# A change to a kernel

A Trainium2 kernel in raw Bass. Each change is traced through the code before it is run; then its result is given, and at the end why.

## The inputs

From the reference program:

~~~python
kernel_name = 'mk_gnn_preln_d1_gnn_r8_425aab'
_drawn_inputs = setup_inputs
def setup_inputs(seed: int=0):
    np.random.seed(seed)
    _w = jnp.asarray
    def _rec_inputs():
        import jax
        import jax.numpy as jnp
        _gk = jax.random.key(seed)
        x = -0.000202 + 1 * jax.random.normal(jax.random.fold_in(_gk, 1), (12500, 128), jnp.float32)
        _s = jax.random.randint(jax.random.fold_in(_gk, 2), (100000,), 0, 12500, jnp.int32)
        _d = jax.random.randint(jax.random.fold_in(_gk, 3), (100000,), 0, 12500, jnp.int32)
        _loop = jnp.arange(12500, dtype=jnp.int32)
        src = jnp.concatenate([_s, _d, _loop])
        dst = jnp.concatenate([_d, _s, _loop])
        _o = jnp.argsort(dst, stable=True)
        src = src[_o]
        dst = dst[_o]
        edge_attr_16 = 0.000254156 + 0.999948 * jax.random.normal(jax.random.fold_in(_gk, 11), (212500, 16), jnp.float32)
        return (x, src, dst, edge_attr_16)
    x, src, dst, edge_attr_16 = _rec_inputs()
    def _L0_gnn_setup():
        import jax, jax.numpy as jnp
        import numpy as np
        N, E = (6250, 100000)
        D, ED, L = (128, 16, 3)
        key = jax.random.key(seed)
        ks = jax.random.split(key, 16)
        inp = {'x': jax.random.normal(ks[0], (N, D), jnp.float32), 'edge_index': jax.random.randint(ks[1], (2, E), 0, N, jnp.int64), 'edge_attr': jax.random.normal(ks[2], (E, ED), jnp.float32), 'enc_w': jax.random.normal(ks[3], (D, D), jnp.float32) / np.sqrt(D), 'enc_b': jnp.zeros((D,), jnp.float32), 'edge_w': jax.random.normal(ks[4], (L, ED, D), jnp.float32) / np.sqrt(ED), 'edge_b': jnp.zeros((L, D), jnp.float32), 'mlp_w1': jax.random.normal(ks[5], (L, D, 2 * D), jnp.float32) / np.sqrt(D), 'mlp_b1': jnp.zeros((L, 2 * D), jnp.float32), 'mlp_w2': jax.random.normal(ks[6], (L, 2 * D, D), jnp.float32) / np.sqrt(2 * D), 'mlp_b2': jnp.zeros((L, D), jnp.float32), 'eps': jnp.zeros((L,), jnp.float32), 'out_w': jax.random.normal(ks[7], (D * (L + 1), D), jnp.float32) / np.sqrt(D * (L + 1)), 'out_b': jnp.zeros((D,), jnp.float32)}
        return inp
    _L0_gnn_all = _L0_gnn_setup()
    _L0_gnn_in = {k: v for k, v in _L0_gnn_all.items() if k in ('enc_w', 'enc_b', 'edge_w', 'edge_b', 'mlp_w1', 'mlp_b1', 'mlp_w2', 'mlp_b2', 'eps', 'out_w', 'out_b')}
    del _L0_gnn_all
    return {'x': x, 'src': src, 'dst': dst, 'edge_attr_16': edge_attr_16, 'L0_gnn_enc_w': _L0_gnn_in['enc_w'], 'L0_gnn_enc_b': _L0_gnn_in['enc_b'], 'L0_gnn_edge_w': _L0_gnn_in['edge_w'], 'L0_gnn_edge_b': _L0_gnn_in['edge_b'], 'L0_gnn_mlp_w1': _L0_gnn_in['mlp_w1'], 'L0_gnn_mlp_b1': _L0_gnn_in['mlp_b1'], 'L0_gnn_mlp_w2': _L0_gnn_in['mlp_w2'], 'L0_gnn_mlp_b2': _L0_gnn_in['mlp_b2'], 'L0_gnn_eps': _L0_gnn_in['eps'], 'L0_gnn_out_w': _L0_gnn_in['out_w'], 'L0_gnn_out_b': _L0_gnn_in['out_b']}
def setup_inputs(seed=0):
    import zlib
    import numpy as np
    out = dict(_drawn_inputs(seed))
    spreads = {'L0_gnn_enc_b': (0.0, 0.1),
     'L0_gnn_edge_b': (0.0, 0.1),
     'L0_gnn_mlp_b1': (0.0, 0.1),
     'L0_gnn_mlp_b2': (0.0, 0.1),
     'L0_gnn_eps': (0.0, 0.1),
     'L0_gnn_out_b': (0.0, 0.1)}
    factors = {}
    for name, (base, spread) in spreads.items():
        noise = np.random.default_rng([zlib.crc32(name.encode()), seed]).standard_normal(out[name].shape)
        drawn = base * np.exp(spread * noise) if base else spread * noise
        out[name] = jnp.asarray(drawn.astype(out[name].dtype))
    for name, factor in factors.items():
        out[name] = (out[name] * factor).astype(out[name].dtype)
    return out
~~~

## The kernel

This version passes the check below. Parts that the changes do not touch are left out, as marked.

~~~python
import concourse.bass as bass
from concourse import mybir
from contextlib import ExitStack
P = 128
D = 128
KE = 16
WIN = 64
TG = 4
EP = P
HB = 8
RING = 16
UT = 4
UC = UT * P
XP = 20
FIRST = 8
LAST = 2
EARLY = 64
NE_PS = 4
NA_PS = 2
AHEAD = 8
KEPT = 5
NTERM = 8
BATCH = 4
NHOT = 2 * BATCH
S0 = 32
N0 = 4
def gnn_kernel(nc, x_t, src_t, dst_t, dst_g, ea_t, enc_w, enc_b, edge_w, edge_b, w1, b1, w2, b2,
               eps, out_w, out_b, out, edges, nodes):
    f32, i32 = mybir.dt.float32, mybir.dt.int32
    ALU, ACT, AX = mybir.AluOpType, mybir.ActivationFunctionType, mybir.AxisListType
    NT = x_t.shape[1] // D
    NP = NT * P
    NI = NT // UT
    ND = (-(-nodes // P) - LAST) // UT
    NU = ND + 1
    NR = ND * UT + LAST
    NTR = -(-edges // EP)
    NG = -(-NTR // TG)
    GL = NTR - (NG - 1) * TG
    NFULL = (NG - 1) // RING
    REST = NG - NFULL * RING
    NTE = src_t.shape[1]
    NGP = NTE // TG
    NB = NGP // HB
    NBU = NG // HB
    NQ = NG // BATCH
    L = w1.shape[0]
    assert REST == RING and NG % (2 * BATCH) == 0 and RING == 2 * AHEAD and AHEAD == HB == 2 * BATCH
    HC = w1.shape[2] // D
    GR = 4
    KA = TG * KE + 1
    parts = [0, FIRST] + list(range(XP, NT + 1, XP))
    NPARTS = len(parts) - 1
    assert NT % XP == 0 and FIRST % UT == 0 and FIRST < XP and XP % UT == 0 and HC == 2 and NI > 8
    assert ND * UT + LAST == -(-nodes // P) and NB == -(-NG // HB) and NGP <= P * GR and NI <= NBU
    h_table = [nc.dram_tensor(f"h_table{u}", (NR * P, D), f32).ap() for u in range(2)]
    h_units = [h[0:ND * UC, :].rearrange("(i p j) d -> p i (j d)", p=P, j=UT) for h in h_table]
    h_last = [h[ND * UC:NR * P, :].rearrange("(p j) d -> p (j d)", j=LAST) for h in h_table]
    spans_dram = nc.dram_tensor("spans", (2, NGP), i32).ap()
    ctx = ExitStack()
    with ctx:
        def sb(name, shape, dt=f32):
            return ctx.enter_context(nc.sbuf_tensor(name, shape, dt))
        def sem(name):
            return ctx.enter_context(nc.semaphore(name))
        def sems(name, n):
            return [sem(f"{name}{i}") for i in range(n)]
        out_acc = sb("out_acc", [P, NT, D])
        agg_t = sb("agg_t", [P, NP + WIN])
        rows = sb("rows", [P, RING, TG, D])
        attr = [sb(f"attr{i}", [KA, HB * EP]) for i in range(2)]
        idx = sb("idx", [P, NTE], i32)
        far_idx = sb("far_idx", [P, TG], i32)
        far_attr = sb("far_attr", [KA, EP])
        terms = sb("terms", [P, NTERM, TG, D])
        onehot = sb("onehot", [P, NHOT, TG, WIN])
        dst_rel = sb("dst_rel", [P, NTE])
        lo = sb("lo", [NGP // GR, 2, GR])
        span = sb("span", [NGP // GR, GR])
        spans_i = sb("spans_i", [NGP // GR, 2, GR], i32)
        base_row = sb("base_row", [1, NGP], i32)
        far_row = sb("far_row", [1, NGP], i32)
        span_row = sb("span_row", [1, NGP], i32)
        span_max = sb("span_max", [1, 1], i32)
        later_lo = [sb(f"later_lo{i}", [1, 2 * NB]) for i in range(2)]
        ends_i = sb("ends_i", [1, ND], i32)
        ends = sb("ends", [1, ND])
        block_i = sb("block_i", [1, NB], i32)
        block_f = sb("block_f", [1, NB])
        no_far = sb("no_far", [1, 1])
        upto = sb("upto", [1, NB + 1])
        unit_at = sb("unit_at", [1, NB + 1], i32)
        extra = sb("extra", [1, 1], i32)
        iota = sb("iota", [P, WIN])
# ... lines 95 to 112 left out
        vs = sb("vs", [P, NT])
        std = sb("std", [P, NT])
        rstd = sb("rstd", [P, NT])
        nmr = sb("nmr", [P, NT])
        hid = sb("hid", [P, HC, UC])
        h_t = sb("h_t", [P, UC])
        h_n = sb("h_n", [P, UT, D])
        p_hn = [rows[:, u, :, :] for u in range(4)]
        p_rows = [rows[:, 4 + u, :, :] for u in range(4)]
        encb_row = h_t[KA - 1:KA, 0:D]
        early = rows[:, 8:12, :, :].rearrange("p r t d -> p (r t d)")
        dst_n = early[0:NGP // GR, 0:GR * TG * EP].bitcast(i32).rearrange("c (g e) -> c g e", g=GR)
        below = early[0:1, 0:NB * ND].rearrange("a (b i) -> a b i", i=ND)
        dst_i = rows[:, 12:16, :, :].rearrange("p r t d -> p (r t d)")[0:EP, 0:NTE].bitcast(i32)
        hot_flat = onehot[:, :, :, :].rearrange("p r t w -> p (r t w)")
        base_all = hot_flat[:, 0:NGP].bitcast(i32)
        iota_i = hot_flat[:, NGP + 6 * NT:NGP + 6 * NT + WIN].bitcast(i32)
        stats = hot_flat[:, NGP:NGP + 6 * NT].rearrange("p (t s) -> p t s", s=6)
        bank = [ctx.enter_context(nc.psum_tensor(f"bank{i}", [P, 512], f32)) for i in range(8)]
        e_ps = [bank[i] for i in (0, 1, 2, 5)]
        agg_ps = bank[3:3 + NA_PS]
        iota_ps = [ps[:, BATCH * WIN:(BATCH + 1) * WIN] for ps in agg_ps]
        zh_ps, zt_ps = bank[6], bank[7]
        turn_ps, enc_ps, h_ps = bank[0:2], bank[3:5], bank[6:8]
        o0_ps = bank[6:8]
# ... lines 138 to 149 left out
        s_eps = sem("s_eps")
        s_ready = sem("s_ready")
        s_stats = sem("s_stats")
        s_var = sem("s_var")
# ... lines 154 to 198 left out
        N_PAR = 7
        N_CONST = 10
        block = ctx.enter_context(nc.Block())
        def by_tile(cols, tiles):
            return cols.rearrange("d (p j) -> d j p", j=tiles)
        def take(eng, s, n):
            eng.wait_ge(s, n)
            eng.sem_clear(s)
        def wait_apart(eng, s, n):
            eng.wait_ge(s, n)
            eng.sem_inc(s_passed[eng.engine], 1)
        def part_ahead(i):
            return (i + 7) // (XP // UT) + 1, (i + 7) % (XP // UT)
        def by_act(i):
            part, u = part_ahead(i)
            return u in (1, 2, 3) if part < NPARTS else i % 2 == 1
        def wait_copied(eng, i):
            alike = sum(by_act(j) == by_act(i) for j in range(i + 1))
            eng.wait_ge(p_copied_a if by_act(i) else p_copied_v, alike)
        def load_extra(eng):
            eng.wait_ge(s_ready, 1)
            return eng.value_load(extra[0:1, 0:1], min_val=0, max_val=NP // WIN + 1)
        def far_passes(eng, n, one_pass, after=None, before=None):
            with eng.If(n > 0):
                if before:
                    before()
                with eng.Fori(0, n):
                    one_pass()
                if after:
                    after()
        def load_unit(eng, hb):
            return eng.value_load(unit_at[0:1, bass.ds(hb, 1)], min_val=0, max_val=ND)
        def unit_before(unit):
            return nc.s_assert_within(unit - 1, 0, ND - 1, skip_runtime_bounds_check_because=(
                "the table holds 1 to ND or 0, and 0 is branched around"))
        def real_tiles(body, k):
            return GL if isinstance(body, int) and k == REST - 1 else TG
        def uses_of_slot(slot):
            return NFULL + (slot < REST)
        def uses_of_half(half):
            return NFULL + (REST > half * HB)
        def load_left(eng):
            return eng.value_load(unit_at[0:1, NBU:NBU + 1], min_val=0, max_val=ND)
        def nodes_left(eng, first, node_body, before=None):
            with eng.If(first < ND):
                if before:
                    before()
                with eng.Fori(first, ND) as i:
                    node_body(i)
        def load_x(eng, part):
            t = slice(parts[part], parts[part + 1])
            eng.dma_start(out_acc[:, t, :], x_t[:, t.start * D:t.stop * D].rearrange("p (t d) -> p t d", d=D))\
               .then_inc(s_x[part], 16)
        @block.sync
        def _(sp):
            for i in range(NI):
                wait_copied(sp, i)
                made = p_rows[i % 4].rearrange("p t d -> p (t d)")
                if i < ND:
                    sp.dma_start(h_units[0][:, i, :], made).then_inc(p_stored[i % 4], 16)
                else:
                    sp.dma_start(h_last[0], made[:, 0:LAST * D]).then_inc(p_stored[i % 4], 16)
                if i == 12:
# ... lines 262 to 276 left out
                if i == 16:
                    sp.dma_start(eps1[:, 0:L], eps.partition_broadcast(P)).then_inc(s_par, 16)
                    sp.dma_start(outw[:, :, :], out_w.rearrange("(l k) n -> k l n", k=D)).then_inc(s_par, 16)
                    sp.dma_start(outb[:, :], out_b.partition_broadcast(P)).then_inc(s_par, 16)
            def load_attr(body, half):
                sp.dma_start(attr[half][0:KA - 1, :], ea_t[:, bass.ds((body * 2 + half) * (HB * EP), HB * EP)])\
                  .then_inc(attr_in[half], 16)
            load_attr(0, 0)
            sp.dma_start(dst_n, dst_g.rearrange("c (g e) -> c g e", g=GR)).then_inc(s_dst, 16)
# ... lines 286 to 289 left out
            for l in range(L):
                def far_pass():
                    with sp.Fori(0, NG) as g:
                        take(sp, f_next, 1)
                        sp.dma_start(far_idx[0:EP, :], src_t[:, bass.ds(g * TG, TG)]).then_inc(f_idx, 16)
                        sp.dma_start(far_attr[0:KA - 1, :], ea_t[:, bass.ds(g * EP, EP)]).then_inc(f_attr, 16)
                def store(i):
                    if l < L - 1:
                        sp.wait_ge(rows_ready, i + (l * NU + 1 + N0))
                        sp.dma_start(h_units[(l + 1) % 2][:, bass.ds(i, 1), :],
                                     h_n[:, :, :].rearrange("p t d -> p (t d)").unsqueeze(1)).then_inc(stored, 16)
                    else:
                        sp.wait_ge(o_added, i + (l * NU + 1 + N0))
                        sp.dma_start(out[:, bass.ds(i * (UT * D), UT * D)].rearrange("p (t d) -> p t d", d=D),
                                     out_acc[:, bass.ds(i * UT, UT), :]).then_inc(s_out, 16)
                def store_unit(hb):
                    unit = load_unit(sp, hb)
                    with sp.If(unit > 0):
                        store(unit_before(unit))
                with nc.Fori(1, NFULL + 1, engines=(mybir.EngineType.SP,), hint_back_edge=True) as c:
                    for half in range(2):
                        sp.wait_ge(e_done, c * RING + (l * NG + half * HB + S0 - HB))
                        load_attr(c, half)
                        store_unit(c * 2 + (half - 2))
                for half in range(2):
                    if l < L - 1:
                        sp.wait_ge(e_done, NFULL * RING + l * NG + half * HB + HB + S0)
                        load_attr(0, half)
                    store_unit(NFULL * 2 + half)
                first = load_left(sp)
                far_passes(sp, n_far, far_pass)
                nodes_left(sp, first, store)
                if l < L - 1:
                    sp.wait_ge(rows_ready, ND + l * NU + (1 + N0))
                    sp.dma_start(h_last[(l + 1) % 2], h_n[:, 0:LAST, :].rearrange("p t d -> p (t d)"))\
                      .then_inc(stored, 16)
            sp.wait_ge(o_added, L * NU + N0)
            sp.dma_start(out[:, ND * UT * D:NR * D].rearrange("p (t d) -> p t d", d=D), out_acc[:, ND * UT:NR, :])\
              .then_inc(s_out, 16)
            sp.wait_ge(stored, (L - 1) * NU * 16 + 16)
            sp.wait_ge(s_out, 16 * NU)
        @block.gpsimd
        def _(g):
            g.sem_inc(stored, 16)
            g.memset(ident[:, :], 0.0).then_inc(s_const, 1)
            g.iota(iota_i, pattern=[[1, WIN]], base=0, channel_multiplier=0).then_inc(s_const, 1)
            g.iota(ends_i[:, :], pattern=[[UC, ND]], base=UC, channel_multiplier=0).then_inc(s_const, 1)
            g.iota(block_i[:, :], pattern=[[1, NB]], base=0, channel_multiplier=0).then_inc(s_const, 1)
            g.memset(eps1[:, L:L + 1], 0.0).then_inc(s_const, 1)
            g.memset(lneps[:, :], 1e-5).then_inc(s_const, 1)
            g.memset(agg_t[:, NP:NP + WIN], 0.0).then_inc(s_const, 1)
            for i in range(2):
                g.memset(later_lo[i][:, NB:2 * NB], float(2 * NP)).then_inc(s_const, 1)
            g.wait_ge(s_const, N_CONST - 1)
            g.affine_select(out=ident[:, :], in_=ident[:, :], compare_op=ALU.not_equal, fill=1.0, base=0,
# ... lines 345 to 359 left out
            def gather(l, dst, index):
                return g.indirect_dma_start(dst, None, h_table[l % 2], bass.IndirectOffsetOnAxis(ap=index, axis=0))
            for u in range(4):
                g.wait_ge(p_stored[u], (NI + 3 - u) // 4 * 16)
            for l in range(L):
                if l:
                    g.wait_ge(stored, l * NU * 16 + 16)
                def far_pass():
                    with g.Fori(0, NG):
                        take(g, f_idx, 16)
                        for j in range(TG):
                            gather(l, rows[0:EP, RING - 1, j, :], far_idx[0:EP, j:j + 1]).then_inc(f_rows, 16)
                        g.wait_ge(f_rows, 16 * TG)
                        g.inc_swdge_sem([f_rows], [16 * TG], mode="sub")
                        g.sem_inc(f_got, 1)
                for group in range(NG):
                    slot = group % RING
                    if l == 0 and group == 0:
                        g.wait_ge(idx_in, 16)
                    if l == 0 and group == EARLY // TG:
                        g.wait_ge(idx_late, 16)
                    if l == 0 and group == HB:
                        g.wait_ge(s_ready, 1)
                    if (l or group >= RING) and group % BATCH == 0:
                        g.wait_ge(agg_done, l * NQ + (group - RING) // BATCH + 1 + S0)
                    tiles = min(TG, NTR - group * TG)
                    if tiles < TG:
                        g.inc_swdge_sem([gathered[slot]], [16 * (TG - tiles)], mode="add")
                    for t in range(group * TG, group * TG + tiles):
                        gather(l, rows[0:EP, slot, t % TG, :], idx[0:EP, t:t + 1]).then_inc(gathered[slot], 16)
                far_passes(g, load_extra(g), far_pass)
        @block.scalar
        def _(act):
            for s in (hid_ready, h_ready):
                act.sem_inc(s, N0)
# ... lines 395 to 400 left out
            def roots(part):
                t = slice(parts[part], parts[part + 1])
                act.wait_ge(s_var, part + 1)
                nc.scalar.activation(std[:, t], var[:, t], ACT.Sqrt, bias=lneps[:, 0:1], scale=1.0 / D)\
                  .then_inc(s_std, 1)
            def normalise(i):
                if i * UT in parts:
                    act.wait_ge(s_norm, parts.index(i * UT) + 1)
                if i >= 4:
                    act.wait_ge(p_turn, i - 3)
                t = i * UT
                nc.scalar.activation(p_hn[i % 4][:, 0, :], out_acc[:, t, :], ACT.Relu, bias=nmr[:, t:t + 1],
                                     scale=rstd[:, t:t + 1]).then_inc(p_norm_a, 1)
            def keep_turned(i):
                act.wait_ge(p_turn, i + 1)
                nc.scalar.activation(agg_t[:, i * UC:(i + 1) * UC], turn_ps[i % 2][:, :], ACT.Relu)\
                  .then_inc(p_kept, 1)
            def copy_rows(i):
                act.wait_ge(p_h, i + 1)
                if i >= 4:
                    act.wait_ge(p_stored[i % 4], i // 4 * 16)
                nc.scalar.copy(p_rows[i % 4], h_ps[i % 2][:, :].rearrange("p (t d) -> p t d", d=D)).then_inc(p_copied_a, 1)
# ... lines 423 to 426 left out
            for i in range(NI):
                keep_turned(i)
                part, u = part_ahead(i)
                if part < NPARTS and u == 4:
                    roots(part)
                if i + 2 < NI:
                    normalise(i + 2)
                if i and by_act(i - 1):
                    copy_rows(i - 1)
            if by_act(NI - 1):
                copy_rows(NI - 1)
            act.sem_inc(placed, S0)
            def keep_terms(l, b, k):
                tiles = real_tiles(b, k)
                act.wait_ge(e_done, b * RING + (l * NG + k + 1 + S0))
                nc.scalar.copy(terms[0:EP, k % NTERM, 0:tiles, :],
                               e_ps[k % NE_PS][0:EP, 0:tiles * D].rearrange("p (t d) -> p t d", d=D))\
                  .then_inc(placed, 1)
            act.wait_ge(s_eps, 1)
            for i in range(NI):
# ... lines 447 to 459 left out
                    act.wait_ge(o0_done, i - 1)
                nc.scalar.activation(hid[:, i % 2, :], enc_ps[i % 2][:, :], ACT.Identity, bias=encb[:, 0:1])\
                  .then_inc(h0_ready, 1)
                tiles = UT if i < ND else LAST
                real = slice(i * UC, i * UC + tiles * P)
                seed = dict(func=ACT.Identity, bias=encb1[:, 0:1], scale=eps1[:, 0:1])
                last = nc.scalar.activation(by_tile(agg_t[:, real], tiles),
                                            enc_ps[i % 2][:, 0:tiles * P].rearrange("d (j p) -> d j p", j=tiles),
                                            **seed)
                if real.stop < (i + 1) * UC:
                    last = nc.scalar.activation(agg_t[:, real.stop:NP], enc_ps[i % 2][:, tiles * P:UC], **seed)
                last.then_inc(seeded0, 1)
                if HB <= i < HB + KEPT:
                    keep_terms(0, 0, i - HB)
            def far_pass():
                with act.Fori(0, NG):
                    take(act, f_sum, 1)
                    nc.scalar.activation(rows[0:EP, RING - 1, :, :], rows[0:EP, RING - 1, :, :], ACT.Relu)\
                      .then_inc(f_msg, 1)
            n_far = load_extra(act)
            def load_weights(l):
                act.dma_start(w1s[:, :], w1[l, :, :]).then_inc(s_w, 16)
                act.dma_start(w2s[:, :, :], w2[l, :, :].rearrange("(c p) n -> p c n", p=D))\
                   .then_inc(s_w, 16)
            for l in range(L):
                load_weights(l)
                def relu_z(i, cols=UC):
                    n = i + l * NU
                    for c, ps in enumerate((zh_ps, zt_ps)):
                        wait_apart(act, z_done, n * HC + (c + 1 + N0))
                        nc.scalar.activation(hid[:, c, 0:cols], ps[:, 0:cols], ACT.Relu,
                                             bias=b1s[:, l * HC + c:l * HC + c + 1])\
                          .then_inc(hid_ready, 1)
                def relu_h(i, cols=UC):
                    n = i + l * NU
                    act.wait_ge(h_done, n + (1 + N0))
                    act.wait_ge(o_done, n + N0)
                    wait_apart(act, seeded, (L - 1) * NU + N0 if l == L - 1 else n + N0)
                    nc.scalar.activation(h_t[:, 0:cols], zh_ps[:, 0:cols], ACT.Relu, bias=b2s[:, l:l + 1])\
                      .then_inc(h_ready, 1)
                def node_body(i):
                    relu_z(i)
                    relu_h(i)
                def edge_body(b):
                    for k in range(RING):
                        half, kk = k // HB, k % HB
                        if kk == 0:
                            unit = load_unit(act, b * 2 + half)
                        act.wait_ge(summed, b * RING + (l * NG + k + 1 + S0))
                        part = rows[0:EP, k, 0:real_tiles(b, k), :]
                        nc.scalar.activation(part, part, ACT.Relu).then_inc(relued, 1)
                        if k + KEPT < RING:
                            keep_terms(l, b, k + KEPT)
                        elif not isinstance(b, int):
                            keep_terms(l, b + 1, k + KEPT - RING)
                        elif l < L - 1:
                            keep_terms(l + 1, 0, k + KEPT - RING)
                        if kk in (3, 5):
                            with act.If(unit > 0):
                                (relu_z if kk == 3 else relu_h)(unit_before(unit))
                with nc.Fori(0, NFULL, engines=(mybir.EngineType.Activation,), hint_back_edge=True) as b:
                    edge_body(b)
                edge_body(NFULL)
                first = load_left(act)
                far_passes(act, n_far, far_pass)
                nodes_left(act, first, node_body)
                relu_z(ND, LAST * P)
                relu_h(ND, LAST * P)
        @block.tensor
        def _(pe):
            pe.sem_inc(e_done, S0)
            pe.sem_inc(agg_done, S0)
# ... lines 532 to 534 left out
            def turn(i):
                pe.wait_ge(p_norm_a, i + 1)
                pe.wait_ge(p_norm_g, i + 1)
                if i >= 2:
                    pe.wait_ge(p_kept, i - 1)
                for j in range(UT):
                    last = nc.tensor.transpose(turn_ps[i % 2][:, j * P:(j + 1) * P], p_hn[i % 4][:, j, :], ident[:, :])
                last.then_inc(p_turn, 1)
            def h0_rows(i):
                pe.wait_ge(p_kept, i + 1)
                if i >= 2:
                    wait_copied(pe, i - 2)
                for j in range(UT):
                    cols = slice((i * UT + j) * P, (i * UT + j + 1) * P)
                    last = nc.tensor.matmul(h_ps[i % 2][:, j * D:(j + 1) * D], agg_t[:, cols], encw[:, :],
                                            start=True, stop=True)
                last.then_inc(p_h, 1)
            def h0_turned(i):
                if i >= 2:
                    pe.wait_ge(seeded0, i - 1)
                nc.tensor.matmul(enc_ps[i % 2][:, :], encw[:, :], agg_t[:, i * UC:(i + 1) * UC], start=True, stop=True)\
                  .then_inc(h0_enc, 1)
            def o0(i):
                pe.wait_ge(h0_ready, i + 1)
                if i >= 2:
                    pe.wait_ge(o0_added, i - 1)
                for j in range(UT):
                    last = nc.tensor.matmul(o0_ps[i % 2][:, j * D:(j + 1) * D], hid[:, i % 2, j * P:(j + 1) * P],
                                            outw[:, 0, :], start=True, stop=True)
                last.then_inc(o0_done, 1)
# ... lines 565 to 572 left out
            def edge_terms(dst, cols, l, tiles=TG):
                return nc.tensor.matmul(dst[0:EP, 0:tiles * D], cols, edgew[:, l, 0:tiles * D], start=True, stop=True)
            def e_terms(l, b, k):
                half, kk = k // HB, k % HB
                if kk == 0:
                    wait_apart(pe, attr_in[half], (b + (l * uses_of_half(half) + 1)) * 16)
                pe.wait_ge(placed, b * RING + (l * NG + k + 1 - NE_PS + S0))
                edge_terms(e_ps[k % NE_PS], attr[half][:, kk * EP:(kk + 1) * EP], l, real_tiles(b, k))\
                    .then_inc(e_done, 1)
            h0_turned(0)
            wait_copied(pe, NI - 2)
            wait_copied(pe, NI - 1)
            for i in range(NI):
                if i + 1 < NI:
                    h0_turned(i + 1)
                o0(i)
                if i == HB:
                    pe.wait_ge(edge_bias, 1)
                if HB <= i < HB + AHEAD:
                    e_terms(0, 0, i - HB)
            pe.wait_ge(seeded0, NI)
            pe.wait_ge(o0_added, NI)
            def window_sums(dst, slot, hot_slot, tiles=TG):
                for j in range(tiles):
                    last = nc.tensor.matmul(dst, rows[0:EP, slot, j, :], onehot[0:EP, hot_slot, j, :],
                                            start=(j == 0), stop=(j == tiles - 1))
                return last
            n_far = load_extra(pe)
            for l in range(L):
                def far_pass():
                    with pe.Fori(0, NG):
                        take(pe, f_attr, 16)
                        edge_terms(e_ps[0], far_attr[:, :], l).then_inc(f_e, 1)
                        take(pe, f_hot, 1)
                        take(pe, f_msg, 1)
                        window_sums(agg_ps[0][:, 0:WIN], RING - 1, NHOT - 1).then_inc(f_agg, 1)
                def node_z(i, cols=UC):
                    n = l * NU + i
                    moving = agg_t[:, bass.ds(i * UC, cols)]
                    pe.wait_ge(o_added, n + N0)
                    nc.tensor.matmul(zh_ps[:, 0:cols], w1s[:, 0:D], moving, start=True, stop=True).then_inc(z_done, 1)
                    pe.wait_ge(rows_ready, (L - 1) * NU + N0 if l == L - 1 else n + N0)
                    nc.tensor.matmul(zt_ps[:, 0:cols], w1s[:, D:2 * D], moving, start=True, stop=True).then_inc(z_done, 1)
                def node_h(i, cols=UC):
                    n = l * NU + i
                    for c in range(HC):
                        pe.wait_ge(hid_ready, n * HC + (c + 1 + N0))
                        last = nc.tensor.matmul(zh_ps[:, 0:cols], w2s[:, c, :], hid[:, c, 0:cols], start=(c == 0),
                                                stop=(c == HC - 1))
                    last.then_inc(h_done, 1)
                def node_out(i, tiles=UT):
                    n = l * NU + i
                    cols = by_tile(h_t[:, 0:tiles * P], tiles)
                    pe.wait_ge(h_ready, n + (1 + N0))
                    if l < L - 1:
                        for j in range(tiles):
                            last = nc.tensor.transpose(zt_ps[:, j * P:(j + 1) * P], cols[:, j, :], ident[:, :])
                        last.then_inc(tr_done, 1)
                    for j in range(tiles):
                        last = nc.tensor.matmul(zh_ps[:, j * D:(j + 1) * D], cols[:, j, :], outw[:, l + 1, :],
                                                start=True, stop=True)
                    last.then_inc(o_done, 1)
                def node_body(i):
                    node_z(i)
                    node_h(i)
                    node_out(i)
                pe.wait_ge(s_w, l * 32 + 32)
                def sums(b, k):
                    batch, i = k // BATCH, k % BATCH
                    if i == 0:
                        pe.wait_ge(hot_made, b * (RING // BATCH) + (l * NQ + batch + 1 + S0))
                    pe.wait_ge(relued, b * RING + (l * NG + k + 1))
                    last = window_sums(agg_ps[batch % NA_PS][:, i * WIN:(i + 1) * WIN], k, k % NHOT, real_tiles(b, k))
                    if i == BATCH - 1:
                        last.then_inc(agg_done, 1)
                def edge_body(b):
                    for k in range(RING):
                        half, kk = k // HB, k % HB
                        if kk == 0:
                            unit = load_unit(pe, b * 2 + half)
                        if k < AHEAD:
                            e_terms(l, b, k + AHEAD)
                        elif not isinstance(b, int):
                            e_terms(l, b + 1, k - AHEAD)
                        elif l < L - 1:
                            e_terms(l + 1, 0, k - AHEAD)
                        sums(b, k)
                        if kk in (2, 4, 6):
                            with pe.If(unit > 0):
                                if kk == 2:
                                    wait_apart(pe, added, b * RING + (l * NG + half * HB + S0))
                                    node_z(unit_before(unit))
                                elif kk == 4:
                                    node_h(unit_before(unit))
                                else:
                                    node_out(unit_before(unit))
                def all_added():
                    wait_apart(pe, added, l * NG + (NG + S0))
                with nc.Fori(0, NFULL, engines=(mybir.EngineType.PE,), hint_back_edge=True) as b:
                    edge_body(b)
                first = load_left(pe)
                edge_body(NFULL)
                far_passes(pe, n_far, far_pass, lambda: take(pe, f_all, 1), all_added)
                nodes_left(pe, first, node_body, all_added)
                all_added()
                node_z(ND, LAST * P)
                node_h(ND, LAST * P)
                node_out(ND, LAST)
        @block.vector
        def _(dve):
# ... lines 683 to 689 left out
            def own(ins):
                step[0] += 1
                ins.then_inc(s_step, 1)
                dve.wait_ge(s_step, step[0])
            dve.wait_ge(s_const, N_CONST)
            def tile_stats(part, first, n):
                if first == 0:
                    dve.wait_ge(s_x[part], 16)
                for t in range(parts[part] + first, parts[part] + first + n):
                    v.bn_stats(stats[:, t, :], out_acc[:, t, :]).then_inc(s_stats, 1)
            def variance(part):
                t = slice(parts[part], parts[part + 1])
                dve.wait_ge(s_stats, parts[part + 1])
                own(v.tensor_tensor(dif[:, t], stats[:, t, 1], stats[:, t, 4], ALU.subtract))
                own(v.scalar_tensor_tensor(out=dif[:, t], in0=dif[:, t], scalar=0.25 * D, in1=dif[:, t], op0=ALU.mult,
                                           op1=ALU.mult))
                own(v.tensor_tensor(vs[:, t], stats[:, t, 2], stats[:, t, 5], ALU.add))
                v.tensor_tensor(var[:, t], dif[:, t], vs[:, t], ALU.add).then_inc(s_var, 1)
                own(v.tensor_tensor(mean[:, t], stats[:, t, 1], stats[:, t, 4], ALU.add))
            def scale_and_shift(part):
                t = slice(parts[part], parts[part + 1])
                dve.wait_ge(s_std, part + 1)
                own(v.reciprocal(rstd[:, t], std[:, t]))
                v.scalar_tensor_tensor(out=nmr[:, t], in0=mean[:, t], scalar=-0.5, in1=rstd[:, t], op0=ALU.mult,
                                       op1=ALU.mult).then_inc(s_norm, 1)
            def copy_rows(i):
                dve.wait_ge(p_h, i + 1)
                if i >= 4:
                    dve.wait_ge(p_stored[i % 4], i // 4 * 16)
                v.tensor_copy(p_rows[i % 4], h_ps[i % 2][:, :].rearrange("p (t d) -> p t d", d=D)).then_inc(p_copied_v, 1)
            def find_spans():
                dve.wait_ge(s_dst, 16)
                own(v.tensor_reduce(lo[:, 0, :], dst_n, AX.X, ALU.min))
                own(v.tensor_reduce(lo[:, 1, :], dst_n, AX.X, ALU.max))
                own(v.tensor_tensor(span[:, :], lo[:, 1, :], lo[:, 0, :], ALU.subtract))
                own(v.tensor_copy(spans_i[:, 0, :], lo[:, 0, :]))
                v.tensor_copy(spans_i[:, 1, :], span[:, :]).then_inc(s_span, 1)
            def find_units():
# ... lines 728 to 732 left out
                cur = 0
                own(v.tensor_reduce(later_lo[cur][:, 0:NB], base_row[:, :].rearrange("a (b g) -> a b g", g=HB), AX.X,
                                    ALU.min))
                reach = 1
                while reach < NB:
                    own(v.tensor_tensor(later_lo[1 - cur][:, 0:NB], later_lo[cur][:, 0:NB],
                                        later_lo[cur][:, reach:NB + reach], ALU.min))
                    cur, reach = 1 - cur, 2 * reach
                own(v.tensor_tensor(below, later_lo[cur][:, 0:NB].unsqueeze(2).broadcast_to([1, NB, ND]),
                                    ends[:, :].unsqueeze(1).broadcast_to([1, NB, ND]), ALU.is_ge))
                done = later_lo
                own(v.tensor_reduce(done[0][:, NB:2 * NB], below, AX.X, ALU.add))
                own(v.tensor_scalar(done[0][:, NB:2 * NB], done[0][:, NB:2 * NB], no_far[:, 0:1], None, ALU.mult))
                own(v.tensor_tensor(done[0][:, NB:2 * NB], done[0][:, NB:2 * NB], block_f[:, :], ALU.subtract))
                for i in range(2):
                    own(v.tensor_scalar(done[i][:, 0:NB], block_f[:, :], 0.0, 1.0, ALU.mult, ALU.add))
                own(v.tensor_copy(done[1][:, NB:2 * NB], done[0][:, NB:2 * NB]))
                cur, reach = 0, 1
                while reach < NB:
                    own(v.tensor_tensor(done[1 - cur][:, NB:2 * NB], done[cur][:, NB:2 * NB],
                                        done[cur][:, NB - reach:2 * NB - reach], ALU.min))
                    cur, reach = 1 - cur, 2 * reach
                own(v.tensor_scalar(done[cur][:, NB:2 * NB], done[cur][:, NB:2 * NB], 1.0, None, ALU.min))
                own(v.tensor_scalar(upto[:, 0:1], block_f[:, 0:1], 0.0, None, ALU.mult))
                own(v.tensor_tensor(upto[:, 1:NB + 1], done[cur][:, NB:2 * NB], block_f[:, :], ALU.add))
# ... lines 758 to 810 left out
            def one_hot(slot, numbers, g, tiles=TG):
                return v.tensor_tensor(onehot[0:EP, slot, 0:tiles, :],
                                       numbers[0:EP, :].unsqueeze(1).broadcast_to([EP, tiles, WIN]),
                                       dst_rel[0:EP, bass.ds(g * TG, tiles)].unsqueeze(2).broadcast_to([EP, tiles, WIN]),
                                       ALU.is_equal)
            def load_base(table, g):
                return dve.value_load(table[0:1, bass.ds(g, 1)], min_val=0, max_val=NP)
            def add_window(base, ps):
                cols = agg_t[:, bass.ds(base, WIN)]
                return v.tensor_tensor(cols, ps, cols, ALU.add)
            def add_terms(slot, ps, tiles=TG):
                part = rows[0:EP, slot, 0:tiles, :]
                return v.tensor_tensor(part, ps[0:EP, 0:tiles * D].rearrange("p (t d) -> p t d", d=D), part, ALU.add)
            def far_pass():
                v.tensor_scalar(iota_far[:, :], iota_far[:, :], float(WIN), None, ALU.add).then_inc(f_shift, 1)
                v.tensor_scalar(far_row[:, :], far_row[:, :], float(WIN), float(NP), ALU.add, ALU.min)\
                 .then_inc(f_shift, 1)
                take(dve, f_shift, 2)
                with dve.Fori(0, NG) as g:
                    dve.sem_inc(f_next, 1)
                    one_hot(NHOT - 1, iota_far[:, :], g).then_inc(f_hot, 1)
                    take(dve, f_e, 1)
                    take(dve, f_got, 1)
                    add_terms(RING - 1, e_ps[0]).then_inc(f_sum, 1)
                    base = load_base(far_row, g)
                    take(dve, f_agg, 1)
                    add_window(base, agg_ps[0][:, 0:WIN]).then_inc(f_add, 1)
                    take(dve, f_add, 1)
            def windows_back():
                v.tensor_copy(iota_far[:, :], iota[:, :]).then_inc(f_shift, 1)
                v.tensor_copy(far_row[:, :], base_row[:, :]).then_inc(f_shift, 1)
                take(dve, f_shift, 2)
                dve.sem_inc(f_all, 1)
# ... lines 844 to 849 left out
            for l in range(L):
                dve.wait_ge(seeded, l * NU + N0)
                def node_take(i, tiles=UT):
# ... lines 853 to 862 left out
                    v.tensor_tensor(acc, zh_ps[:, 0:tiles * P].rearrange("p (t d) -> p t d", d=D), acc, ALU.add)\
                     .then_inc(o_added, 1)
                def one_hots(b, batch):
                    for k in range(batch * BATCH, (batch + 1) * BATCH):
                        last = one_hot(k % NHOT, iota_ps[batch % NA_PS], b * RING + k, real_tiles(b, k))
                    last.then_inc(hot_made, 1)
                def add_group(b, k):
                    tiles = real_tiles(b, k)
                    dve.wait_ge(placed, b * RING + (l * NG + k + 1 + S0))
                    dve.wait_ge(gathered[k], (b + (l * uses_of_slot(k) + 1)) * (16 * TG))
                    part = rows[0:EP, k, 0:tiles, :]
                    v.tensor_tensor(part, terms[0:EP, k % NTERM, 0:tiles, :], part, ALU.add).then_inc(summed, 1)
                def add_groups(b, batch, first, count):
                    for k in range(batch * BATCH + first, batch * BATCH + first + count):
                        add_group(b, k)
                def accumulate(b, batch):
                    at = [dve.snap(bases[k], min_val=0, max_val=NP)
                          for k in range(batch * BATCH, (batch + 1) * BATCH)]
                    dve.wait_ge(agg_done, b * (RING // BATCH) + (l * NQ + batch + 1 + S0))
                    for base, k in zip(at, range(batch * BATCH, (batch + 1) * BATCH)):
                        dve.wait_ge(added, b * RING + (l * NG + k + S0))
                        i = k % BATCH
                        add_window(base, agg_ps[batch % NA_PS][:, i * WIN:(i + 1) * WIN]).then_inc(added, 1)
                def load_bases(b, half):
                    dve.load(bases[half * HB:(half + 1) * HB], base_row[0:1, bass.ds(b * RING + half * HB, HB)])
                def take_unit(hb):
                    unit = load_unit(dve, hb)
                    with dve.If(unit > 0):
                        node_take(unit_before(unit))
                if l == 0:
                    one_hots(0, 0)
                one_hots(0, 1)
                add_groups(0, 0, 0, BATCH)
                with nc.Fori(0, NFULL, engines=(mybir.EngineType.DVE,), hint_back_edge=True) as b:
                    for half in range(2):
                        load_bases(b, half)
                        for batch in range(2 * half, 2 * half + 2):
                            later, then = (b, batch + 1) if batch < 3 else (b + 1, 0)
                            add_groups(later, then, 0, 3)
                            accumulate(b, batch)
                            if batch < 2:
                                one_hots(b, batch + 2)
                            else:
                                one_hots(b + 1, batch - 2)
                            add_groups(later, then, 3, 1)
                            if batch % 2 == 0:
                                take_unit(b * 2 + half)
                for half in range(2):
                    load_bases(NFULL, half)
                    for batch in range(2 * half, 2 * half + 2):
                        if batch < 3:
                            add_groups(NFULL, batch + 1, 0, 3)
                        if batch == 3:
                            take_unit(NFULL * 2 + 1)
                        accumulate(NFULL, batch)
                        if batch < 2:
                            one_hots(NFULL, batch + 2)
                        elif batch == 2 and l < L - 1:
                            one_hots(0, 0)
                        if batch < 3:
                            add_groups(NFULL, batch + 1, 3, 1)
                        if batch == 0:
                            take_unit(NFULL * 2)
                first = load_left(dve)
                far_passes(dve, n_far, far_pass, windows_back, lambda: dve.wait_ge(added, l * NG + (NG + S0)))
                nodes_left(dve, first, node_take)
                node_take(ND, LAST)
def _node_order(n):
    import numpy as np
    units = (-(-n // P) - LAST) // UT
    tiles = -(-n // (P * XP)) * XP
    order = np.arange(tiles * P).reshape(tiles, P).T.copy()
    for first, count in [(i * UT, UT) for i in range(units)] + [(units * UT, LAST)]:
        order[:, first:first + count] = first * P + np.arange(P * count).reshape(P, count)
    return order
def kernel(x, src, dst, edge_attr_16, L0_gnn_enc_w, L0_gnn_enc_b, L0_gnn_edge_w, L0_gnn_edge_b, L0_gnn_mlp_w1,
           L0_gnn_mlp_b1, L0_gnn_mlp_w2, L0_gnn_mlp_b2, L0_gnn_eps, L0_gnn_out_w, L0_gnn_out_b):
# ... lines 940 to 943 left out
    n, e = x.shape[0], src.shape[0]
    ep = -(-e // (EP * TG * HB)) * EP * TG * HB
    src_p = np.zeros(ep, src.dtype)
    src_p[:e] = src
# ... lines 948 to 973 left out
    args = {k: nc.dram_tensor(k, a.shape, mybir.dt.from_np(a.dtype), kind="ExternalInput").ap()
            for k, a in arrays.items()}
    args["out"] = nc.dram_tensor("out", arrays["x_t"].shape, mybir.dt.float32, kind="ExternalOutput").ap()
# ... lines 977 to 980 left out
    y[order] = got
    return y[:n]
~~~

## The check

Each version is built for the chip and then run in the instruction-level simulator with its race detector on. The run must end, and the outputs must be finite and agree with the reference within bounds. A version can fail by a data race, a semaphore race, a deadlock, NaN or inf, wrong values, a read of memory that it has not written, or a refusal by the build. The simulator fills memory that was never written with NaN and refuses most reads of bytes that still belong to an earlier tile.

## Change 1, to the kernel above

~~~diff
--- before.py
+++ after.py
@@ -7,8 +7,9 @@
 WIN = 64
 TG = 4
 EP = P
-HB = 8
-RING = 16
+HB = 4
+RING = 8
+SLOTS = 16
 UT = 4
 UC = UT * P
 XP = 20
@@ -45,7 +46,7 @@
     NBU = NG // HB
     NQ = NG // BATCH
     L = w1.shape[0]
-    assert REST == RING and NG % (2 * BATCH) == 0 and RING == 2 * AHEAD and AHEAD == HB == 2 * BATCH
+    assert REST == RING == AHEAD == 2 * HB and HB == BATCH and NG % RING == 0
     HC = w1.shape[2] // D
     GR = 4
     KA = TG * KE + 1
@@ -67,7 +68,7 @@
             return [sem(f"{name}{i}") for i in range(n)]
         out_acc = sb("out_acc", [P, NT, D])
         agg_t = sb("agg_t", [P, NP + WIN])
-        rows = sb("rows", [P, RING, TG, D])
+        rows = sb("rows", [P, SLOTS, TG, D])
         attr = [sb(f"attr{i}", [KA, HB * EP]) for i in range(2)]
         idx = sb("idx", [P, NTE], i32)
         far_idx = sb("far_idx", [P, TG], i32)
@@ -122,7 +123,7 @@
         encb_row = h_t[KA - 1:KA, 0:D]
         early = rows[:, 8:12, :, :].rearrange("p r t d -> p (r t d)")
         dst_n = early[0:NGP // GR, 0:GR * TG * EP].bitcast(i32).rearrange("c (g e) -> c g e", g=GR)
-        below = early[0:1, 0:NB * ND].rearrange("a (b i) -> a b i", i=ND)
+        below = terms[0:1, :, :, :].rearrange("a r t d -> a (r t d)")[:, 0:NB * ND].rearrange("a (b i) -> a b i", i=ND)
         dst_i = rows[:, 12:16, :, :].rearrange("p r t d -> p (r t d)")[0:EP, 0:NTE].bitcast(i32)
         hot_flat = onehot[:, :, :, :].rearrange("p r t w -> p (r t w)")
         base_all = hot_flat[:, 0:NGP].bitcast(i32)
@@ -378,8 +379,6 @@
                         g.wait_ge(idx_in, 16)
                     if l == 0 and group == EARLY // TG:
                         g.wait_ge(idx_late, 16)
-                    if l == 0 and group == HB:
-                        g.wait_ge(s_ready, 1)
                     if (l or group >= RING) and group % BATCH == 0:
                         g.wait_ge(agg_done, l * NQ + (group - RING) // BATCH + 1 + S0)
                     tiles = min(TG, NTR - group * TG)
@@ -469,8 +468,10 @@
                 if real.stop < (i + 1) * UC:
                     last = nc.scalar.activation(agg_t[:, real.stop:NP], enc_ps[i % 2][:, tiles * P:UC], **seed)
                 last.then_inc(seeded0, 1)
-                if HB <= i < HB + KEPT:
-                    keep_terms(0, 0, i - HB)
+                if i == AHEAD:
+                    act.wait_ge(s_ready, 1)
+                if AHEAD <= i < AHEAD + KEPT:
+                    keep_terms(0, 0, i - AHEAD)
             def far_pass():
                 with act.Fori(0, NG):
                     take(act, f_sum, 1)
@@ -514,9 +515,9 @@
                             keep_terms(l, b + 1, k + KEPT - RING)
                         elif l < L - 1:
                             keep_terms(l + 1, 0, k + KEPT - RING)
-                        if kk in (3, 5):
+                        if kk in (2, 3):
                             with act.If(unit > 0):
-                                (relu_z if kk == 3 else relu_h)(unit_before(unit))
+                                (relu_z if kk == 2 else relu_h)(unit_before(unit))
                 with nc.Fori(0, NFULL, engines=(mybir.EngineType.Activation,), hint_back_edge=True) as b:
                     edge_body(b)
                 edge_body(NFULL)
@@ -586,10 +587,10 @@
                 if i + 1 < NI:
                     h0_turned(i + 1)
                 o0(i)
-                if i == HB:
+                if i == AHEAD:
                     pe.wait_ge(edge_bias, 1)
-                if HB <= i < HB + AHEAD:
-                    e_terms(0, 0, i - HB)
+                if AHEAD <= i < 2 * AHEAD:
+                    e_terms(0, 0, i - AHEAD)
             pe.wait_ge(seeded0, NI)
             pe.wait_ge(o0_added, NI)
             def window_sums(dst, slot, hot_slot, tiles=TG):
@@ -650,21 +651,18 @@
                         half, kk = k // HB, k % HB
                         if kk == 0:
                             unit = load_unit(pe, b * 2 + half)
-                        if k < AHEAD:
-                            e_terms(l, b, k + AHEAD)
-                        elif not isinstance(b, int):
-                            e_terms(l, b + 1, k - AHEAD)
+                        if not isinstance(b, int):
+                            e_terms(l, b + 1, k)
                         elif l < L - 1:
-                            e_terms(l + 1, 0, k - AHEAD)
+                            e_terms(l + 1, 0, k)
                         sums(b, k)
-                        if kk in (2, 4, 6):
+                        if kk in (2, 3):
                             with pe.If(unit > 0):
                                 if kk == 2:
                                     wait_apart(pe, added, b * RING + (l * NG + half * HB + S0))
                                     node_z(unit_before(unit))
-                                elif kk == 4:
+                                else:
                                     node_h(unit_before(unit))
-                                else:
                                     node_out(unit_before(unit))
                 def all_added():
                     wait_apart(pe, added, l * NG + (NG + S0))
@@ -893,36 +891,25 @@
                     one_hots(0, 0)
                 one_hots(0, 1)
                 add_groups(0, 0, 0, BATCH)
+                take_unit(0)
                 with nc.Fori(0, NFULL, engines=(mybir.EngineType.DVE,), hint_back_edge=True) as b:
-                    for half in range(2):
-                        load_bases(b, half)
-                        for batch in range(2 * half, 2 * half + 2):
-                            later, then = (b, batch + 1) if batch < 3 else (b + 1, 0)
-                            add_groups(later, then, 0, 3)
-                            accumulate(b, batch)
-                            if batch < 2:
-                                one_hots(b, batch + 2)
-                            else:
-                                one_hots(b + 1, batch - 2)
-                            add_groups(later, then, 3, 1)
-                            if batch % 2 == 0:
-                                take_unit(b * 2 + half)
-                for half in range(2):
-                    load_bases(NFULL, half)
-                    for batch in range(2 * half, 2 * half + 2):
-                        if batch < 3:
-                            add_groups(NFULL, batch + 1, 0, 3)
-                        if batch == 3:
-                            take_unit(NFULL * 2 + 1)
-                        accumulate(NFULL, batch)
-                        if batch < 2:
-                            one_hots(NFULL, batch + 2)
-                        elif batch == 2 and l < L - 1:
-                            one_hots(0, 0)
-                        if batch < 3:
-                            add_groups(NFULL, batch + 1, 3, 1)
-                        if batch == 0:
-                            take_unit(NFULL * 2)
+                    for batch in range(2):
+                        load_bases(b, batch)
+                        later, then = (b, 1) if batch == 0 else (b + 1, 0)
+                        add_groups(later, then, 0, 3)
+                        accumulate(b, batch)
+                        one_hots(b + 1, batch)
+                        add_groups(later, then, 3, 1)
+                        take_unit(b * 2 + (batch + 1))
+                load_bases(NFULL, 0)
+                load_bases(NFULL, 1)
+                add_groups(NFULL, 1, 0, 3)
+                accumulate(NFULL, 0)
+                if l < L - 1:
+                    one_hots(0, 0)
+                add_groups(NFULL, 1, 3, 1)
+                take_unit(NFULL * 2 + 1)
+                accumulate(NFULL, 1)
                 first = load_left(dve)
                 far_passes(dve, n_far, far_pass, windows_back, lambda: dve.wait_ge(added, l * NG + (NG + S0)))
                 nodes_left(dve, first, node_take)
~~~

### Trace

1. The hunks in order.
- Constants: HB 8→4, RING 16→8, new SLOTS=16.
- The assert is rewritten.
- `rows` is sized by SLOTS, so its bytes are unchanged.
- `below` moves from `early` to `terms`.
- gpsimd loses `wait_ge(s_ready, 1)` at group HB.
- act gains `wait_ge(s_ready, 1)` at i == AHEAD, and its first `keep_terms` stay at i = 8..12.
- act node steps move to kk 2 and 3.
- PE prologue indices are spelled with AHEAD, still i = 8..15.
- PE edge body: `e_terms` now runs a whole ring ahead, with node_z at kk 2 and node_h plus node_out at kk 3.
- DVE: two batches per body, one `take_unit(0)` ahead of the loop, later units after each batch, and a new tail.

2. Numbers. edges = 212500 gives NTR = 1661 and NG = 416. GL = 1661 - 415*4 = 1. NFULL = 415//8 = 51 and REST = 416 - 408 = 8. The padding gives NTE = 1664, NGP = 416, NB = NBU = 104, NQ = 104. NT = 100, NI = 25, ND = 24. The assert holds: REST, RING, AHEAD and 2*HB are all 8, HB == BATCH == 4, and 416 % 8 = 0. `NI <= NBU` and `NGP <= 512` hold too.

3. Does `below` fit, and who else uses those bytes? It needs 104*24 = 2496 elements. The old `early` has 2048, while `terms` has 8*4*128 = 4096, so it fits. `keep_terms(0, 0, 0)` on act is the first other writer of `terms`. It follows `act.wait_ge(s_ready, 1)`, and `load_extra` ties s_ready to the finished `extra`. find_units is partly left out, so the exact increment and its place in the DVE order are unseen. Nothing printed contradicts the order.

4. Removed gpsimd wait. It protected `early` (slots 8..11) and `dst_i` (12..15). Gathers now write `slot = group % RING`, 0..7, so those bytes are not reached. Slots 0..7 held p_hn and p_rows, and the p_stored waits ahead of the gathers still cover them. Slot reuse: group 8 waits agg_done 0+1+S0, which is batch 0, the reader of slots 0..3. Group 0 of layer 1 waits 104 - 2 + 1 = 103 batches, and the 103rd is the last user of slots 0..3. Closed.

5. Attribute buffers. SP at c=1, half 0 waits e_done 8 + 0 + S0 - 4 = S0+4, the end of body 0 half 0. Half 1 waits S0+8. Both come from the PE prologue. In general body c overwrites body c-1, whose end is 8(c-1) + 4half + 4 = 8c + 4half - 4, the same value. Each half has 52 uses per layer, matching `uses_of_half`.

6. Can the node order lock up? Take body b, half 0, unit nonzero.
- PE at kk=2: `sums`, then node_z. Act relus k=2, keeps k+5, then does relu_z. PE at kk=3 does `e_terms`, whose placed wait needs act's keep from iteration 2, which precedes relu_z. Then come `sums`, node_h and node_out, and act's relu_h in iteration 3 supplies h_ready.
- DVE's take for hb = 2b+2 comes after groups 0..3 of body b+1 are summed and their one-hots made. The take for 2b+1 comes after group 7 of body b is summed. So PE can reach node_out in each case.
- SP's load for body b+1 half 1 follows store_unit(2b), whose take precedes it. The last loop trip, b = 50, takes 102, and the tail takes 103.
No cycle is found in these lines.

7. One-hot slots and PSUM. `one_hots(b + 1, batch)` follows `accumulate(b, batch)`, which waits for that batch's agg_done, so the PE has finished both the slots and the bank that holds the iota. The next PE write of that bank waits hot_made for the new batch. Order holds.

8. Now the tile counts. `real_tiles` returns `GL if isinstance(body, int) and k == REST - 1 else TG`. It treats any int body as the last one when k is REST-1. Formerly REST-1 = 15, and calls with body 0 used only k up to 7. Now REST-1 = 7. Which body-0 calls reach k = 7?
- The PE prologue runs `e_terms(0, 0, i - AHEAD)` for i = 8..15, so k = 7 is included.
- PE in the last body: `e_terms(l + 1, 0, k)` reaches k = 7.
- DVE: `one_hots(0, 1)` covers k = 4..7.
Each of these sees `real_tiles(0, 7)` = GL = 1, though group 7 really has four tiles.

9. Following the one-hots. `one_hots(0, 1)` at k=7 writes `onehot[0:EP, 7, 0:1, :]`, flat elements 1792..1855. Tiles 1..3, elements 1856..2047, are not written. Do earlier aliases cover them? base_all is 0..415, stats is 416..1015, and iota_i is 1016..1079. None reaches 1856. Slot 7 was not touched by `one_hots(0, 0)`, which fills slots 0..3. Lines of the DVE prologue are left out, but no printed alias into this region exists.

10. Following the read. In layer 0 the PE loop has register b. At b = 0, k = 7, `sums(b, 7)` calls `window_sums(..., k % NHOT, real_tiles(b, k))` with body not an int, so tiles = 4. The matmuls for j = 1, 2, 3 take `onehot[0:EP, 7, j, :]` as the moving operand. These 192 columns were never written and hold the simulator's NaN. The sums land in agg_ps[1], columns 192..255, all NaN. `accumulate(b, 1)` adds them through `add_window` to 64 columns of agg_t. Nothing covers this: one_hots(b+1, 1) writes slot 7 in full only after agg_done for that batch.

11. The terms of the same group are also wrong. `e_terms(0, 0, 7)` writes columns 0..127 of e_ps[3], bank 5. Act's `keep_terms(l, b, 7)`, with register b = 0, copies all 512 columns. Columns 128..511 still hold group 3's terms, written by `e_terms(0, 0, 3)`. These are finite but belong to other edges. The same happens at the start of layers 1 and 2. By itself this would give wrong values.

12. Does the NaN reach something checked? Windows in agg_t feed node_z for their nodes. The matmul carries NaN into zh_ps and zt_ps, and the path through relu and h may or may not keep it under Relu, but the PSUM and agg_t contents are already NaN on the way. Space is not an issue: `rows` is unchanged, attr halves shrink, and the NB-sized rows are small.

13. Weighing. The one-hot fault is certain on every schedule and is met at the first trip of layer 0, group 7. The finite term error sits beside it and would show only as a mismatch later. The underlying act is a read of bytes never written. The memory is filled with NaN rather than refused, so the expected sign is NaN out of the window sums. If an unseen line had initialised the tail of `onehot`, wrong values would remain. The forecast is a failure by NaN.

Verdict before the run: it produces NaN or inf (chance of passing: 3 in 100).

### Result

The version read memory that it had not written, or went out of bounds.

~~~text
RuntimeError: Attempt to read data for sbuf tensor onehot (id: 15) accessed memory that's uninitialized
~~~

## Trying a fix

Steps 8 to 10 found this: the uninitialized `onehot` in the message fits tiles 1 to 3 of slot 7, skipped through `real_tiles(0, 7)`. A repair must reserve `GL` for body `NFULL`; doing so in `real_tiles` also mends the `e_terms` calls of step 11.

~~~diff
--- before.py
+++ after.py
@@ -234,5 +234,5 @@
                 "the table holds 1 to ND or 0, and 0 is branched around"))
         def real_tiles(body, k):
-            return GL if isinstance(body, int) and k == REST - 1 else TG
+            return GL if isinstance(body, int) and body == NFULL and k == REST - 1 else TG
         def uses_of_slot(slot):
             return NFULL + (slot < REST)
~~~

Body 0 now gets four tiles at k = 7 on PE and DVE, so slot 7 and bank 5 are filled before they are read. The tail calls with `NFULL` keep one tile. A remaining risk is the last trip, where `one_hots(b + 1, 1)` reads `dst_rel` columns 1661 to 1663: they lie inside `NTE`, but their writing is in left-out lines and only likely. The other counts agree, so a pass is expected. Chance of passing: 85 in 100.

The patched version passed the check.

The pass confirms the cure: the writers for body 0 now supply as many tiles as their readers take, and no wait was added. It also settles the forecast's guess about left-out lines, since `dst_rel` columns 1661 to 1663 raised no refusal. The `e_terms` half shares the one condition and was not tested alone. Nothing of the change is given up. The patched version was not run on a chip.

## Why change 1 failed

What decides the case is the code's own tile count together with the check's rule against reading unwritten memory: a reader may take only tiles that its writer filled. `real_tiles` recognised the last body by its Python type alone. Before the change `REST - 1` was 15, and calls with body 0 went no further than k = 7, so they could not meet the short count.

A chip would be harmed: by the code, leftover bytes would enter the window sums, and columns 128 to 511 of the group's terms would belong to group 3 (not run).

The trace in hindsight. The cause was found, but the form of the failure was misjudged. Steps 8 to 10 decided it.

Step 13 is false where it says "filled with NaN rather than refused". The simulator refused the read itself, so the NaN sums that steps 10 and 12 expect in PSUM and `agg_t` were not reached.

The result settles the doubt in steps 9 and 13 over left-out DVE lines: part of `onehot` was still unwritten. Step 3 rested on the left-out `find_units`; the patched version's pass bears out its order. The second fault, in step 11, is real by the code, and the patched version does not have it.

To carry over. When a ring or unroll constant changes, re-evaluate each helper that recognises the last iteration by an argument's Python type and a slot number, for calls with literal 0 as well, in the prologue or for the next layer. Compare the tile count of each writer with that of its reader: the writer must fill at least the tiles that the reader takes.
